# A change to a kernel

A Trainium2 kernel in raw Bass. Each change is traced through the code before it is run; then its result is given, and at the end why.

## The inputs

The reference program's inputs, by name, type and shape:

~~~text
x: float32 [32, 112, 256]
ctx_512: float32 [32, 375, 128]
g_xattn: float32 [1]
g_ffn: float32 [1]
L0_xattn_Wq: float32 [256, 1024]
L0_xattn_Wk: float32 [128, 1024]
L0_xattn_Wv: float32 [128, 1024]
L0_xattn_Wo: float32 [1024, 256]
L0_xattn_bo: float32 [256]
L0_ffn_router_w: float32 [256, 14]
L0_ffn_rms_w: float32 [14, 256]
L0_ffn_w1: float32 [14, 256, 512]
L0_ffn_w2: float32 [14, 512, 256]
L0_ffn_rms_w_s: float32 [2, 256]
L0_ffn_w1_s: float32 [2, 256, 512]
L0_ffn_w2_s: float32 [2, 512, 256]
~~~

## The kernel

This version passes the check below. Parts that the changes do not touch are left out, as marked.

~~~python
from contextlib import ExitStack
import numpy as np
import concourse.bass as bass
from concourse import mybir
ALU = mybir.AluOpType
ACT = mybir.ActivationFunctionType
F32 = mybir.dt.float32
F32R = mybir.dt.float32r
I32 = mybir.dt.int32
U32 = mybir.dt.uint32
AX = mybir.AxisListType.X
P = 128
# ... lines 13 to 19 left out
E, HID, TOPK, SHARED = 14, 512, 2, 2
# ... lines 21 to 28 left out
def apart(eng):
    eng.nop(nofuse=True)
# ... lines 31 to 137 left out
def attend(nc, io, sb, banks):
    with ExitStack() as ctx:
# ... lines 140 to 194 left out
        NJ = len(JOBS)
        OWN = 5
        FULL = range(NJ)
        LAST = range(OWN)
        FIRST = range(OWN, NJ)
        def job_index(p, k):
            return NJ * p + k + NJ - OWN
        KV1, XT, KV0 = 4, 5, 9
        Q = {u: k for k, (_, kind, u) in enumerate(JOBS) if kind == "q"}
        def kv_job(p, b):
            return job_index(p, KV1) if b else job_index(p - 1, KV0)
        def back(p, i, per_pair, first):
            if i >= 0:
                return p, i
            return None if first else (p - 1, i + per_pair)
        LN_P, LN2_P = 5, 7
        def second_norm(p, s, first):
            for b in range(2):
                for phase, after in (("add", 0), ("aggr", 1), ("roots", 3), ("apply", 6)):
                    t = H * b + 29 + after
                    if t == s:
                        yield phase, p, b
                    if t - 2 * H == s and not first:
                        yield phase, p - 1, b
        block = ctx.enter_context(nc.Block())
        def body_over_pairs(eng, body):
            body(0, FULL)
            with eng.Fori(1, PAIRS - 1) as p:
                body(p, FULL)
            body(PAIRS - 1, LAST)
        @block.sync
        def _(sp):
            def load_x(p):
                need(sp, x_normed, 2 * p)
                if not isinstance(p, int):
                    apart(sp)
                sp.dma_start(x_in[:], io["x"][bass.ds(2 * p, 2)].rearrange("b n d -> n b d")).then_inc(x_landed, 16)
            def load_kv(p, b):
                bi = 2 * p + b
                if not (isinstance(p, int) and p == 0):
                    need(sp, side_done, kv_job(p - 1, b) + 1)
                    apart(sp)
                need(sp, kv_lo_ready, bi - 1)
                apart(sp)
                src = io["ctx"][bass.ds(bi, 1)].rearrange("b (p c) d -> p (b c d)", c=MC)
                sp.dma_start(kv_in[:, b, :], src).then_inc(kv_landed[b], 16)
            def load_res(p, b):
                bi = 2 * p + b
                need(sp, x2_ready, bi - 1)
                apart(sp)
                src = io["x"][bass.ds(bi, 1)].rearrange("b n d -> n (b d)")
                sp.dma_start(x_res[:, b, :], src).then_inc(res_landed[b], 16)
            def load_expert(e):
                need(sp, we_step, WE_STEPS * e)
                apart(sp)
                w = we_in[:].unsqueeze(1)
                sp.dma_start(w[:, :, 0:2 * HID].rearrange("p o (k n) -> p (o k) n", k=2),
                             io["w1"][bass.ds(e, 1)].rearrange("o (k p) n -> p (o k) n", p=P)).then_inc(we_landed, 16)
                sp.dma_start(w[:, :, 2 * HID:].rearrange("p o (j n) -> p (o j) n", j=4),
                             io["w2"][bass.ds(e, 1)].rearrange("o (j p) n -> p (o j) n", p=P)).then_inc(we_landed, 16)
            def store_expert(e):
                sp.wait_ge(we_step, WE_STEPS * e + WE_STEPS)
                apart(sp)
                for i, q in enumerate(("hi", "lo")):
                    sp.dma_start(io["w_split"][bass.ds(e, 1), :, i, :].rearrange("o p n -> p (o n)"),
                                 we[q][:].bitcast(F32)).then_inc(we_stored, 16)
            def store(bi, b):
                sp.wait_ge(h_ready, 2 * bi + 2)
                apart(sp)
                sp.dma_start(io["x2_rows"][bass.ds(bi * N, N)], x2[:, b, :]).then_inc(x_stored[b], 16)
                sp.dma_start(io["h_rows"][bass.ds(bi * N, N)], hrow[:, b, :]).then_inc(h_stored[b], 16)
            load_x(0)
            load_kv(0, 0)
            for k in range(2):
                sp.dma_start(rms_all[:, :, k], io["rms_w"][:, k * P:(k + 1) * P].rearrange("e p -> p e"),
                             allow_slow_non_contiguous=True).then_inc(rms_landed, 16)
            load_kv(0, 1)
            load_res(0, 0)
            load_res(0, 1)
            empty = sb["fill"][:].unsqueeze(1).to_broadcast([P, SLOT_TILES, ROW])
# ... lines 275 to 285 stand in the diff
                    store(2 * p - 1, 1)
                if not last:
                    load_res(p + 1, 0)
                if not first and not last:
                    store_expert(p - 1)
                store(2 * p, 0)
            body_over_pairs(sp, body)
            store(B - 1, 1)
            sp.wait_ge(we_stored, 32 * E)
            sp.wait_ge(slots_filled, 16)
            for b in range(2):
                sp.wait_ge(x_stored[b], 16 * PAIRS)
                sp.wait_ge(h_stored[b], 16 * PAIRS)
        @block.gpsimd
        def _(pool):
            def split_context(p, b):
                bi = 2 * p + b
                pool.wait_ge(kv_landed[b], 16 * p + 16)
                need(pool, z_done, 4 * bi - 4)
                apart(pool)
                nc.gpsimd.tensor_copy(kv["hi"][:, b, :], kv_in[:, b, :]).then_inc(kv_hi_ready, 1)
                pool.wait_ge(kv_hi_ready, bi + 1)
                nc.gpsimd.tensor_tensor(kv["lo"][:, b, :], kv_in[:, b, :], kv["hi"][:, b, :].bitcast(F32),
                                        ALU.subtract).then_inc(kv_lo_ready, 1)
            def add_bias(p, b):
                pool.wait_ge(res_landed[b], 16 * p + 16)
                nc.gpsimd.tensor_tensor(x_res[:, b, :], x_res[:, b, :], sb["bo"][:], ALU.add).then_inc(res_ready, 1)
            def newton(r, sem, base):
                nc.gpsimd.tensor_tensor(r[:, 1, :], r[:, 2, :], r[:, 2, :], ALU.mult).then_inc(sem, 1)
                pool.wait_ge(sem, base + 1)
                nc.gpsimd.tensor_tensor(r[:, 1, :], r[:, 1, :], r[:, 0, :], ALU.mult).then_inc(sem, 1)
                pool.wait_ge(sem, base + 2)
                apart(pool)
                nc.gpsimd.tensor_scalar(r[:, 1, :], r[:, 1, :], -0.5, 1.5, ALU.mult, ALU.add).then_inc(sem, 1)
                pool.wait_ge(sem, base + 3)
                nc.gpsimd.tensor_tensor(r[:, 3, :], r[:, 2, :], r[:, 1, :], ALU.mult).then_inc(sem, 1)
            def ln_root(l):
                pool.wait_ge(ln_aggr, 2 * l + 2)
                apart(pool)
                nc.gpsimd.tensor_scalar(rs[:, 0, :], mv[:, :, 1], LN_EPS, None, ALU.add).then_inc(ln_pool, 1)
                pool.wait_ge(ln_act, 2 * l + 2)
                newton(rs, ln_pool, LN_P * l + 1)
            def ln2_root(bi):
                pool.wait_ge(ln2_aggr, bi + 1)
                apart(pool)
                nc.gpsimd.tensor_scalar(rs2[:, 0, 0:1], mv2[:, 1:2], LN_EPS, None, ALU.add).then_inc(ln2_pool, 1)
                nc.gpsimd.tensor_scalar(rs2[:, 0, 1:2], mv2[:, 1:2], 1 + RMS_EPS, LN_EPS * RMS_EPS,
                                        ALU.mult, ALU.add).then_inc(ln2_pool, 1)
                pool.wait_ge(ln2_act, 2 * bi + 2)
                newton(rs2, ln2_pool, LN2_P * bi + 2)
                pool.wait_ge(ln2_pool, LN2_P * bi + 6)
                nc.gpsimd.tensor_tensor(rs2[:, 1, 0:1], rs2[:, 3, 0:1], rs2[:, 0, 1:2], ALU.mult).then_inc(ln2_pool, 1)
            def split_expert(e):
                done = WE_STEPS * e
                pool.wait_ge(we_landed, 32 * e + 32)
                need(pool, we_stored, 32 * e)
                apart(pool)
                nc.gpsimd.tensor_copy(rms_e[:], rms_all[:, bass.ds(e, 1), :].rearrange("p e k -> p (e k)")).then_inc(we_step, 1)
                pool.wait_ge(we_step, done + 1)
                apart(pool)
                for k in range(2):
                    half = we_in[:, k * HID:(k + 1) * HID]
                    nc.gpsimd.tensor_scalar(half, half, rms_e[:, k:k + 1], None, ALU.mult).then_inc(we_step, 1)
                pool.wait_ge(we_step, done + 3)
                apart(pool)
                for k in range(2):
                    at = slice(k * 2 * HID, (k + 1) * 2 * HID)
                    nc.gpsimd.tensor_copy(we["hi"][:, at], we_in[:, at]).then_inc(we_step, 1)
                pool.wait_ge(we_step, done + 5)
                apart(pool)
                for k in range(2):
                    at = slice(k * 2 * HID, (k + 1) * 2 * HID)
                    nc.gpsimd.tensor_tensor(we["lo"][:, at], we_in[:, at], we["hi"][:, at].bitcast(F32),
                                            ALU.subtract).then_inc(we_step, 1)
            ln_root(0)
            pool.wait_ge(rms_landed, 32)
            def body(p, jobs):
                first = isinstance(p, int) and p == 0
                split_context(p, 0)
                add_bias(p, 0)
                if XT in jobs:
                    ln_root(p + 1)
                if XT in jobs and not first:
                    split_expert(p - 1)
                split_context(p, 1)
                if not first:
# ... lines 372 to 377 left out
        def _(pe):
# ... lines 379 to 453 left out
            def body(p, jobs):
                first = isinstance(p, int) and p == 0
                for s in range(2 * H):
                    scores(p, s // H, s % H)
                    if (s - 1) % 4 < MC and (quad := back(p, (s - 1) // 4 - 2, 8, first)):
# ... lines 459 to 462 left out
                    if head := back(p, s - 3, 2 * H, first):
                        turn(*head)
                    if quad := back(p, (s - 1) // 4 - 3, 8, first):
# ... lines 466 to 477 left out
        def _(act):
# ... lines 479 to 522 left out
            def body(p, jobs):
                first = isinstance(p, int) and p == 0
                nc.scalar.preload_act_table_set("natural_log_exp_and_others")
                for s in range(2 * H):
                    if head := back(p, s - 4, 2 * H, first):
                        turned(*head)
                    exps(p, s)
                    if s % 2 == 0 and (head := back(p, s - 1, 2 * H, first)):
                        norm(*head)
                    if s % 4 == MC and (quad := back(p, s // 4 - 2, 8, first)):
# ... lines 533 to 538 left out
                    for phase, q, b in second_norm(p, s, first):
# ... lines 540 to 552 left out
        def _(dve):
# ... lines 554 to 591 left out
            def ln_aggregate(l):
                dve.wait_ge(ln_stat, 2 * l + 2)
                apart(dve)
# ... lines 595 to 611 left out
            def ln2_aggregate(p, b):
                dve.wait_ge(ln2_stat, 2 * p + b + 1)
                apart(dve)
# ... lines 615 to 627 left out
            def body(p, jobs):
                first = isinstance(p, int) and p == 0
                for s in range(2 * H):
                    norms = list(second_norm(p, s, first))
# ... lines 632 to 635 left out
                    if head := back(p, s - 4, 2 * H, first):
                        turned(*head)
                    if head := back(p, s - 1, 2 * H, first):
                        norm(*head)
                    if s % 4 == MC and (quad := back(p, s // 4 - 2, 8, first)):
# ... lines 641 to 681 left out
def route(nc, io, sb, banks):
    with ExitStack() as ctx:
# ... lines 684 to 711 left out
        code_made, step, exp_done = sem("code_made"), sem("route_step"), sem("gate_exp_done")
# ... lines 713 to 721 left out
        def _(sp):
# ... lines 723 to 730 left out
            def body(g, b, i=None):
                if i is not None or g > 1:
                    sp.wait_ge(l_ready, g - 1)
                    apart(sp)
                sp.dma_start(h_in[:, b, :, :], rows[:, bass.ds(g, 1), :, :].rearrange("p g t d -> p (g t) d")
# ... lines 736 to 745 left out
        def _(pe):
# ... lines 747 to 755 left out
            def logits(g, b):
                pe.wait_ge(hT_lo_ready, 2 * g + 2)
                at = bass.ds(4 * P * g, 4 * P)
# ... lines 759 to 763 left out
                apart(pe)
# ... lines 765 to 781 left out
        def _(act):
            def body(g, b, i=None):
                for k in range(2):
                    act.wait_ge(turned, 2 * g + k + 1)
                    nc.scalar.copy(hT["hi"][:, k, bass.ds(4 * P * g, 4 * P)], banks[2 * b + k][:, :]).then_inc(hT_hi_ready, 1)
# ... lines 787 to 795 left out
        def _(dve):
            def logits(g, b):
# ... lines 798 to 802 left out
                apart(dve)
                inv = h_in[:, b, :, D:D + 1].to_broadcast([P, 4, E])
                nc.vector.tensor_tensor(logit[:, bass.ds(4 * g, 4), :],
# ... lines 806 to 811 left out
            def body(g, b, i=None):
                for k in range(2):
                    at = bass.ds(4 * P * g, 4 * P)
# ... lines 815 to 855 left out
            nc.vector.scalar_tensor_tensor(out=rowsum[:], in0=top[0][:], scalar=TOP_EPS, in1=top[1][:], op0=ALU.add,
                                           op1=ALU.add).then_inc(step, 1)
            dve.wait_ge(step, n + 1)
            nc.vector.reciprocal(rowsum[:], rowsum[:]).then_inc(step, 1)
            dve.wait_ge(step, n + 2)
            for k in range(TOPK):
                nc.vector.scalar_tensor_tensor(out=weight[k][:], in0=top[k][:], scalar=sb["tanh_g"][:, 1:2],
                                               in1=rowsum[:], op0=ALU.mult, op1=ALU.mult).then_inc(step, 1)
            for m, (_, dst, src, scale) in enumerate(weight_parts()):
                dve.wait_ge(w_hi, m + 1)
                nc.vector.scalar_tensor_tensor(out=dst["lo"], in0=src, scalar=scale, in1=dst["hi"].bitcast(F32),
                                               op0=ALU.mult, op1=ALU.subtract).then_inc(w_lo, 1)
            dve.wait_ge(step, n + 4)
            dve.wait_ge(w_lo, 6)
def plan(nc, io, sb, banks):
    with ExitStack() as ctx:
        def buf(name, shape, dt=F32):
            return ctx.enter_context(nc.sbuf_tensor(name, shape, dt))
        def sem(name):
            return ctx.enter_context(nc.semaphore(name))
        both = buf("both", [P, TILES, E])
        ones = buf("ones", [P, P])
        above = buf("above", [P, P])
        smaller = buf("smaller", [P, E, E])
        scan = [buf(f"scan{i}", [P, TILES, E]) for i in range(2)]
        pos = buf("pos", [P, TILES, E])
        count = buf("count", [P, E])
        count_i = buf("count_i", [P, E], I32)
        tiles = buf("tiles", [P, E])
        weighed = buf("weighed", [P, E, E])
        offset = buf("offset", [P, E])
        slot = buf("slot", [P, TILES, TOPK])
        tile_i = buf("tile_i", [1, SLOT_TILES], I32)
        tile_f = buf("tile_f", [1, SLOT_TILES])
        begun = buf("begun", [1, SLOT_TILES, E])
        owner = buf("owner", [1, SLOT_TILES])
        free_f = buf("free_f", [1, E])
        consts, step, counted, meta_ok = sem("plan_consts"), sem("plan_step"), sem("counted"), sem("meta_ok")
        block = ctx.enter_context(nc.Block())
        @block.gpsimd
        def _(pool):
            nc.gpsimd.memset(ones[:], 1.0).then_inc(consts, 1)
            nc.gpsimd.memset(above[:], 1.0).then_inc(consts, 1)
            pool.wait_ge(consts, 2)
            nc.gpsimd.affine_select(out=above[:], in_=above[:], compare_op=ALU.is_ge, fill=0.0, base=-1,
                                    pattern=[[1, P]], channel_multiplier=-1).then_inc(consts, 1)
            nc.gpsimd.memset(smaller[:], 1.0).then_inc(consts, 1)
            pool.wait_ge(consts, 4)
            nc.gpsimd.affine_select(out=smaller[:], in_=smaller[:], compare_op=ALU.is_ge, fill=0.0, base=-1,
                                    pattern=[[1, E], [-1, E]], channel_multiplier=0).then_inc(consts, 1)
            nc.gpsimd.iota(tile_i[:], pattern=[[1, SLOT_TILES]], base=0, channel_multiplier=0).then_inc(consts, 1)
            for k in range(TOPK):
                nc.gpsimd.iota(sb["meta"][:, :, k, 0].bitcast(I32), pattern=[[P, TILES]], base=0,
                               channel_multiplier=1).then_inc(meta_ok, 1)
            pool.wait_ge(meta_ok, 2)
        @block.tensor
        def _(pe):
            pe.wait_ge(consts, 3)
            pe.wait_ge(step, 1)
            for lhs, bank in ((above, banks[0]), (ones, banks[1])):
                nc.tensor.matmul(bank[:, 0:TILES * E], lhs[:], both[:].rearrange("p t e -> p (t e)"), start=True,
                                 stop=True).then_inc(counted, 1)
        @block.vector
        def _(dve):
            def by_tile(t):
                return t[:].unsqueeze(1).to_broadcast([P, TILES, E])
            nc.vector.tensor_tensor(both[:], sb["pick0"][:], sb["pick1"][:], ALU.add).then_inc(step, 1)
            for k in range(TOPK):
                nc.vector.tensor_copy(sb["meta"][:, :, k, 1], sb[f"weight{k}"][:]).then_inc(step, 1)
            dve.wait_ge(consts, 6)
            nc.vector.tensor_copy(tile_f[:], tile_i[:]).then_inc(step, 1)
            nc.vector.memset(scan[0][:, 0:1, :], 0.0).then_inc(step, 1)
            dve.wait_ge(counted, 2)
            total = banks[1][:, 0:TILES * E].rearrange("p (t e) -> p t e", e=E)
            nc.vector.tensor_copy(scan[0][:, 1:TILES, :], total[:, 0:TILES - 1, :]).then_inc(step, 1)
            nc.vector.tensor_reduce(count[:], total.rearrange("p t e -> p e t"), AX, ALU.add).then_inc(step, 1)
            dve.wait_ge(step, 7)
            nc.vector.tensor_scalar(count[:], count[:], float(P - 1), None, ALU.add).then_inc(step, 1)
            dve.wait_ge(step, 8)
            nc.vector.tensor_copy(count_i[:], count[:]).then_inc(step, 1)
# ... lines 936 to 942 stand in the diff
            dve.wait_ge(step, 12)
            nc.vector.tensor_reduce(offset[:], weighed[:], AX, ALU.add).then_inc(step, 1)
            dve.wait_ge(step, 13)
            nc.vector.tensor_tensor(begun[:], tile_f[:].unsqueeze(2).to_broadcast([1, SLOT_TILES, E]),
                                    offset[0:1, :].unsqueeze(1).to_broadcast([1, SLOT_TILES, E]), ALU.is_ge
                                    ).then_inc(step, 1)
            dve.wait_ge(step, 14)
            nc.vector.tensor_reduce(owner[:], begun[:], AX, ALU.add).then_inc(step, 1)
            dve.wait_ge(step, 15)
            nc.vector.tensor_scalar(owner[:], owner[:], -1.0, None, ALU.add).then_inc(step, 1)
            dve.wait_ge(step, 16)
            nc.vector.tensor_copy(sb["expert_of"][:], owner[:]).then_inc(step, 1)
            nc.vector.tensor_scalar(tile_f[:], owner[:], float(RING), -float(RING), ALU.is_ge, ALU.mult).then_inc(step, 1)
            nc.vector.tensor_scalar(free_f[:], offset[0:1, :], 1.0, None, ALU.add).then_inc(step, 1)
            dve.wait_ge(step, 19)
            nc.vector.tensor_tensor(owner[:], owner[:], tile_f[:], ALU.add).then_inc(step, 1)
            nc.vector.tensor_copy(sb["free_at"][:], free_f[:]).then_inc(step, 1)
            dve.wait_ge(step, 20)
            nc.vector.tensor_copy(sb["ring_of"][:], owner[:]).then_inc(step, 1)
            n, src = 22, 0
            for shift in (1, 2, 4, 8, 16):
                old, new = scan[src], scan[1 - src]
                dve.wait_ge(step, n)
                nc.vector.tensor_tensor(new[:, shift:, :], old[:, shift:, :], old[:, 0:TILES - shift, :], ALU.add
                                        ).then_inc(step, 1)
                nc.vector.tensor_copy(new[:, 0:shift, :], old[:, 0:shift, :]).then_inc(step, 1)
                n, src = n + 2, 1 - src
            dve.wait_ge(step, n)
            nc.vector.tensor_tensor(pos[:], scan[src][:], banks[0][:, 0:TILES * E].rearrange("p (t e) -> p t e", e=E),
                                    ALU.add).then_inc(step, 1)
            nc.vector.tensor_scalar(offset[:], offset[:], float(P), None, ALU.mult).then_inc(step, 1)
            dve.wait_ge(step, n + 2)
            nc.vector.tensor_tensor(pos[:], pos[:], by_tile(offset), ALU.add).then_inc(step, 1)
            dve.wait_ge(step, n + 3)
            for k in range(TOPK):
                nc.vector.tensor_tensor(scan[k][:], pos[:], sb[f"pick{k}"][:], ALU.mult).then_inc(step, 1)
            for k in range(TOPK):
                dve.wait_ge(step, n + 4 + k)
                nc.vector.tensor_reduce(slot[:, :, k], scan[k][:], AX, ALU.add).then_inc(step, 1)
            dve.wait_ge(step, n + 7)
            nc.vector.tensor_copy(sb["slot"][:], slot[:]).then_inc(step, 1)
            dve.wait_ge(step, n + 8)
def shared_experts(nc, io, sb, banks):
    with ExitStack() as ctx:
        def buf(what, shape, dt=F32):
            return ctx.enter_context(nc.sbuf_tensor("shared_" + what, shape, dt))
        def sem(what):
            return ctx.enter_context(nc.semaphore("shared_" + what))
        w1 = {q: sb["w1s_" + q] for q in ("hi", "lo")}
        w2 = {q: sb["w2s_" + q] for q in ("hi", "lo")}
        hs = buf("silu", [P, 2, 4 * P])
        hid = {q: buf("hid_" + q, [P, 2, 4, 4 * P], F32R) for q in ("hi", "lo")}
        hT = {q: sb["hT_" + q] for q in ("hi", "lo")}
        acc = buf("acc", [P, TILES, D])
        rows = buf("rows", [P, 2, 4, TOPK, ROW])
        h_done, silu_done, hid_hi, hid_lo = sem("h_done"), sem("silu_done"), sem("hid_hi"), sem("hid_lo")
        o_done, acc_done = sem("o_done"), sem("acc_done")
        index = buf("index", [P, 2, 4, TOPK], U32)
        acc_landed, out_stored = sem("acc_landed"), sem("out_stored")
        rows_landed = [sem(f"rows_landed{b}") for b in range(2)]
        rows_sent = [sem(f"rows_sent{b}") for b in range(2)]
        meta_set = sem("meta_set")
        H_BANK, O_BANK = banks[0:4], banks[4:8]
        def loop_over_groups(eng, body):
            body(0)
            with eng.Fori(1, GROUPS) as g:
                body(g)
        block = ctx.enter_context(nc.Block())
        @block.sync
        def _(sp):
            x2 = io["x2_rows"].rearrange("(t p) d -> p t d", p=P)
            h = io["h_rows"].rearrange("(t p) d -> p t d", p=P)
            out = io["out"][0:TOK].rearrange("(t p) d -> p t d", p=P)
            sp.dma_start(acc[:], x2).then_inc(acc_landed, 16)
            sp.dma_start(io["out"][TOK:TOK + P], sb["fill"][:, 0:D]).then_inc(out_stored, 16)
            def load_rows(g, b):
                for k in range(TOPK):
                    sp.dma_start(rows[:, b, :, k, 0:D], h[:, bass.ds(4 * g, 4), 0:D]).then_inc(rows_landed[b], 16)
            load_rows(0, 0)
            load_rows(1, 1)
            load_experts(sp, io, sb, range(EARLY))
            def store_sums(g):
                sp.wait_ge(acc_done, 8 * g + 8)
                sp.dma_start(out[:, bass.ds(4 * g, 4), :], acc[:, bass.ds(4 * g, 4), :]).then_inc(out_stored, 16)
# ... lines 1027 to 1035 left out
        def _(pool):
            def body(g, b, i=None):
                before = g // 2 if i is None else i
                pool.wait_ge(rows_landed[b], 32 * before + 32)
                apart(pool)
                nc.gpsimd.tensor_copy(rows[:, b, :, :, D:ROW], sb["meta"][:, bass.ds(4 * g, 4), :, :]).then_inc(meta_set, 1)
                nc.gpsimd.tensor_copy(index[:, b, :, :], sb["slot"][:, bass.ds(4 * g, 4), :]).then_inc(meta_set, 1)
                pool.wait_ge(meta_set, 2 * g + 2)
                apart(pool)
                for t in range(4):
                    for k in range(TOPK):
                        nc.gpsimd.indirect_dma_start(io["sorted"], bass.IndirectOffsetOnAxis(ap=index[:, b, t, k:k + 1], axis=0),
# ... lines 1048 to 1057 left out
        def _(pe):
            products = [("hi", "hi"), ("lo", "hi"), ("hi", "lo")]
            def hidden(g, e):
                item = 2 * g + e
                for j in range(4):
                    if not (isinstance(g, int) and item == 0):
                        pe.wait_ge(silu_done, 4 * (item - 1) + j + 1)
                    for n, (k, (w, h)) in enumerate((k, q) for k in range(2) for q in products):
                        last = nc.tensor.matmul(H_BANK[j][:, :], w1[w][:, e, k, j * P:(j + 1) * P],
                                                hT[h][:, k, bass.ds(4 * P * g, 4 * P)], start=n == 0, stop=n == 5)
# ... lines 1068 to 1103 left out
        def _(dve):
            def accumulate(item, g, e):
                for t in range(4):
# ... lines 1107 to 1110 left out
                    tile_ = acc[:, bass.ds(4 * g + t, 1), :].rearrange("p t d -> p (t d)")
# ... lines 1112 to 1127 left out
    for e in experts:
        sp.dma_start(sb["weights"][:, e % RING, :, :].bitcast(F32), io["w_split"][e]).then_inc(sb["w_landed"][e], 16)
def routed_experts(nc, io, sb, banks):
    with ExitStack() as ctx:
        def buf(name, shape, dt=F32):
            return ctx.enter_context(nc.sbuf_tensor("routed_" + name, shape, dt))
        def sem(name):
            return ctx.enter_context(nc.semaphore("routed_" + name))
        weights, expert_of, ring_of, free_at = sb["weights"], sb["expert_of"], sb["ring_of"], sb["free_at"]
        meta = buf("meta", [P, SLOT_TILES, 2])
        h_in = buf("h_in", [P, 2, D])
        hT = {q: buf("hT_" + q, [P, 2, 2, P], F32R) for q in ("hi", "lo")}
        hs = buf("silu", [P, 2, HID])
        hidT = {q: buf("hidT_" + q, [P, 2, 4, P], F32R) for q in ("hi", "lo")}
        y = buf("y", [P, 2, D])
        index = buf("index", [P, 2], U32)
        h_landed = [sem(f"h_landed{b}") for b in range(2)]
        meta_landed, w_ready = sem("meta_landed"), sem("w_ready")
        h_turned, hT_hi, hT_lo = sem("h_turned"), sem("hT_hi"), sem("hT_lo")
        hid_done, silu_ready, hid_turned = sem("hid_done"), sem("silu_ready"), sem("hid_turned")
        hidT_hi, hidT_lo = sem("hidT_hi"), sem("hidT_lo")
        index_set = sem("index_set")
        o_done, y_ready, y_added = sem("o_done"), sem("y_ready"), sem("y_added")
        HT_BANK, H_BANK, T_BANK, O_BANK = banks[0:2], banks[2:4], banks[4:6], banks[6:8]
        rows = io["sorted"].rearrange("(t p) d -> p t d", p=P)
        products = [("hi", 0), ("lo", 0), ("hi", 1)]
        def loop_over_tiles(eng, body):
            body(0, 0, 0)
            body(1, 1, 0)
            with eng.Fori(1, SLOT_TILES // 2 - 1) as i:
                body(2 * i, 0, i)
                body(2 * i + 1, 1, i)
            body(SLOT_TILES - 2, 0, SLOT_TILES // 2 - 1)
            body(SLOT_TILES - 1, 1, SLOT_TILES // 2 - 1)
        def early(t, n):
            return isinstance(t, int) and t < n
        def final(t, n):
            return isinstance(t, int) and t >= SLOT_TILES - n
        block = ctx.enter_context(nc.Block())
        @block.sync
        def _(sp):
            load_experts(sp, io, sb, range(EARLY, 2))
            for b in range(2):
                sp.wait_ge(h_landed[b], 16)
            sp.dma_start(meta[:], rows[:, :, D:ROW]).then_inc(meta_landed, 16)
            load_experts(sp, io, sb, range(2, RING))
            for e in range(RING):
                sp.wait_ge(sb["w_landed"][e], 16)
                sp.nop(nofuse=True).then_inc(w_ready, 1)
            for e in range(RING, E):
                gone = sp.value_load(free_at[0:1, e - RING + 1:e - RING + 2], min_val=1, max_val=SLOT_TILES + 1)
                sp.wait_ge(o_done, gone)
                apart(sp)
                load_experts(sp, io, sb, [e])
                sp.wait_ge(sb["w_landed"][e], 16)
                sp.nop(nofuse=True).then_inc(w_ready, 1)
        @block.gpsimd
        def _(pool):
            pool.wait_ge(meta_landed, 16)
            def body(t, b, i):
                nc.gpsimd.tensor_copy(index[:, b:b + 1], meta[:, bass.ds(t, 1), 0].bitcast(U32)).then_inc(index_set, 1)
                pool.wait_ge(index_set, t + 1)
                pool.wait_ge(y_ready, t + 1)
                if not early(t, 1):
                    pool.wait_ge(y_added, 16 * t)
                apart(pool)
                nc.gpsimd.indirect_dma_start(io["out"], bass.IndirectOffsetOnAxis(ap=index[:, b:b + 1], axis=0), y[:, b, :], None,
                                             compute_op=ALU.add).then_inc(y_added, 16)
            loop_over_tiles(pool, body)
            pool.wait_ge(y_added, 16 * SLOT_TILES)
        @block.tensor
        def _(pe):
            def turn_rows(t, b, i):
                pe.wait_ge(h_landed[b], 16 * i + 16)
                if not early(t, 2):
                    pe.wait_ge(hT_lo, t - 1)
                for k in range(2):
                    last = nc.tensor.transpose(HT_BANK[b][:, k * P:(k + 1) * P], h_in[:, b, k * P:(k + 1) * P],
                                               sb["ident"][:])
                last.then_inc(h_turned, 1)
# ... lines 1208 to 1216 stand in the diff
                for n, (k, (a, lo)) in enumerate((k, q) for k in range(2) for q in products):
                    last = nc.tensor.matmul(H_BANK[b][:, :], hT[a][:, b, k, :], part(slot, lo, slice(k * HID, (k + 1) * HID)),
                                            start=n == 0, stop=n == 5)
                last.then_inc(hid_done, 1)
            def turn_hidden(t, b):
                pe.wait_ge(silu_ready, t + 1)
                if not early(t, 2):
                    pe.wait_ge(hidT_lo, t - 1)
                for j in range(4):
                    last = nc.tensor.transpose(T_BANK[b][:, j * P:(j + 1) * P], hs[:, b, j * P:(j + 1) * P], sb["ident"][:])
                last.then_inc(hid_turned, 1)
            def output(t, b):
                slot = pe.value_load(ring_of[0:1, bass.ds(t, 1)], min_val=0, max_val=RING - 1)
                pe.wait_ge(hidT_lo, t + 1)
                if not early(t, 2):
                    pe.wait_ge(y_ready, t - 1)
                for n, (j, (a, lo)) in enumerate((j, q) for j in range(4) for q in products):
                    at = slice(2 * HID + j * D, 2 * HID + (j + 1) * D)
                    last = nc.tensor.matmul(O_BANK[b][:, 0:D], hidT[a][:, b, j, :], part(slot, lo, at),
                                            start=n == 0, stop=n == 11)
                last.then_inc(o_done, 1)
            def body(t, b, i):
                hidden(t, b)
                if not final(t, 1):
                    turn_rows(t + 1, 1 - b, i + b)
                if not early(t, 1):
                    output(t - 1, 1 - b)
                turn_hidden(t, b)
            pe.nop(nofuse=True).then_inc(o_done, 1)
            turn_rows(0, 0, 0)
            loop_over_tiles(pe, body)
            output(SLOT_TILES - 1, 1)
        @block.scalar
        def _(act):
            def load_rows(t, b):
                act.dma_start(h_in[:, b, :], rows[:, bass.ds(t, 1), 0:D].rearrange("p t d -> p (t d)")).then_inc(h_landed[b], 16)
            load_rows(0, 0)
            load_rows(1, 1)
            def rows_hi(t, b):
                act.wait_ge(h_turned, t + 1)
                if not early(t, 2):
                    act.wait_ge(hid_done, t - 1)
                nc.scalar.copy(hT["hi"][:, b, :, :], HT_BANK[b][:, 0:D].rearrange("p (k n) -> p k n", k=2)).then_inc(hT_hi, 1)
            def hidden_hi(t, b):
                act.wait_ge(hid_turned, t + 1)
                if not early(t, 2):
                    act.wait_ge(o_done, t)
                nc.scalar.copy(hidT["hi"][:, b, :, :], T_BANK[b][:, :].rearrange("p (j n) -> p j n", j=4)).then_inc(hidT_hi, 1)
            def body(t, b, i):
                if not final(t, 1):
                    rows_hi(t + 1, 1 - b)
                act.wait_ge(hid_done, t + 1)
                if not early(t, 2):
                    act.wait_ge(hid_turned, t - 1)
                nc.scalar.activation(hs[:, b, :], H_BANK[b][:, :], ACT.Silu).then_inc(silu_ready, 1)
                if not final(t, 2):
                    act.wait_ge(h_turned, t + 1)
                    apart(act)
                    load_rows(t + 2, b)
                hidden_hi(t, b)
            rows_hi(0, 0)
            loop_over_tiles(act, body)
# ... lines 1279 to 1285 stand in the diff
                dve.wait_ge(hidT_hi, t + 1)
                nc.vector.tensor_tensor(hidT["lo"][:, b, :, :], T_BANK[b][:, :].rearrange("p (j n) -> p j n", j=4),
                                        hidT["hi"][:, b, :, :].bitcast(F32), ALU.subtract).then_inc(hidT_lo, 1)
            def scale(t, b):
                if early(t, 1):
                    dve.wait_ge(meta_landed, 16)
                dve.wait_ge(o_done, t + 2)
                if not early(t, 2):
                    dve.wait_ge(y_added, 16 * t - 16)
                apart(dve)
                nc.vector.tensor_scalar(y[:, b, :], O_BANK[b][:, 0:D], meta[:, bass.ds(t, 1), 1], None, ALU.mult
                                        ).then_inc(y_ready, 1)
            def body(t, b, i):
                if not final(t, 1):
                    rows_lo(t + 1, 1 - b)
                if not early(t, 1):
                    scale(t - 1, 1 - b)
                hidden_lo(t, b)
            rows_lo(0, 0)
            loop_over_tiles(dve, body)
            scale(SLOT_TILES - 1, 1)
def mix(nc, io, sb, banks):
    with ExitStack() as ctx:
        sb["w_landed"] = [ctx.enter_context(nc.semaphore(f"expert{e}_landed")) for e in range(E)]
        at = EARLY * 2 * WSIZE
        for name, shape in (("hT_hi", [P, 2, TOK]), ("hT_lo", [P, 2, TOK]),
                            ("w1s_hi", [P, SHARED, 2, HID]), ("w1s_lo", [P, SHARED, 2, HID]),
                            ("w2s_hi", [P, SHARED, 4, D]), ("w2s_lo", [P, SHARED, 4, D])):
            sb[name] = nc.alloc_sbuf_tensor_at("beside_" + name, shape, F32R, offset=sb["weights_at"] + 4 * at)
            at += int(np.prod(shape[1:]))
        assert at <= RING * 2 * WSIZE
        route(nc, io, sb, banks)
        plan(nc, io, sb, banks)
        shared_experts(nc, io, sb, banks)
        routed_experts(nc, io, sb, banks)
def scratch(nc, io):
    for name, shape in (("x2_rows", (TOK, D)), ("h_rows", (TOK, HW_ROW)), ("sorted", (SLOT_TILES * P, ROW)),
                        ("w_split", (E, P, 2, WSIZE))):
        if name not in io:
            io[name] = nc.dram_tensor(name, shape, F32).ap()
def build(nc, io):
    scratch(nc, io)
    with ExitStack() as ctx:
        def keep(name, shape, dt=F32):
            return ctx.enter_context(nc.sbuf_tensor("keep_" + name, shape, dt))
        sb = {n: keep(n, s, dt) for n, s, dt in KEPT}
        banks = [ctx.enter_context(nc.psum_tensor(f"bank{i}", [P, 512], F32)) for i in range(8)]
        with ExitStack() as ctx2:
            for n, s, dt in SHARED_BUFS:
                if n not in sb:
                    sb[n] = ctx2.enter_context(nc.sbuf_tensor("attend_" + n, s, dt))
            fuse_weights(nc, io, sb, banks)
            attend(nc, io, sb, banks)
        for n, s, dt in MIX_BUFS:
            sb[n] = keep(n, s, dt)
            if n == "weights":
                sb["weights_at"] = nc.sbuf_base - 4 * RING * 2 * WSIZE
        mix(nc, io, sb, banks)
KEPT = [("ident", [P, P], F32), ("tanh_g", [P, 2], F32), ("fill", [P, ROW], F32)]
MIX_BUFS = [("weights", [P, RING, 2, WSIZE], F32R), ("pick0", [P, TILES, E], F32), ("pick1", [P, TILES, E], F32),
            ("ring_of", [1, SLOT_TILES], I32), ("free_at", [1, E], I32), ("weight0", [P, TILES], F32), ("weight1", [P, TILES], F32), ("meta", [P, TILES, TOPK, 2], F32),
            ("slot", [P, TILES, TOPK], U32), ("expert_of", [1, SLOT_TILES], I32)]
NAMES = [("x", "x"), ("ctx", "ctx_512"), ("g_xattn", "g_xattn"), ("g_ffn", "g_ffn"), ("Wq", "L0_xattn_Wq"),
         ("Wk", "L0_xattn_Wk"), ("Wv", "L0_xattn_Wv"), ("Wo", "L0_xattn_Wo"), ("bo", "L0_xattn_bo"),
         ("router_w", "L0_ffn_router_w"), ("rms_w", "L0_ffn_rms_w"), ("w1", "L0_ffn_w1"), ("w2", "L0_ffn_w2"),
         ("rms_w_s", "L0_ffn_rms_w_s"), ("w1_s", "L0_ffn_w1_s"), ("w2_s", "L0_ffn_w2_s")]
def kernel(**inputs):
    import concourse.bacc as bacc
    from concourse.bass_utils import run_bass_kernel_spmd
    nc = bacc.Bacc("TRN2", target_bir_lowering=False, num_devices=1)
    arrays, io = {}, {}
    for short, name in NAMES:
        a = np.ascontiguousarray(inputs[name])
        arrays["in_" + short] = a
        io[short] = nc.dram_tensor("in_" + short, a.shape, mybir.dt.from_np(a.dtype), kind="ExternalInput").ap()
    io["out"] = nc.dram_tensor("out", (TOK + P, D), F32, kind="ExternalOutput").ap()
    build(nc, io)
    r = run_bass_kernel_spmd(nc, [arrays], core_ids=[0])
    return r.results[0]["out"][0:TOK].reshape(B, N, D)
~~~

## The check

Each version is built for the chip and then run in the instruction-level simulator with its race detector on. The run must end, and the outputs must be finite and agree with the reference within bounds. A version can fail by a data race, a semaphore race, a deadlock, NaN or inf, wrong values, a read of memory that it has not written, or a refusal by the build. The simulator fills memory that was never written with NaN and refuses most reads of bytes that still belong to an earlier tile. The race detector takes semaphore waits and drains, with what follows from them, as order. Queue order serves between TensorE's matmuls and transposes, except in the row-tile case below; on another engine it does not order a compute instruction's write after an earlier compute instruction's read, whatever the distance. It also counts as data races, when nothing orders them, two engines on one PSUM bank and 32-partition quadrant, reads included; two matmuls from different row tiles of one tiling mode into one bank and quadrant; and two Pool instructions in which different Q7 cores both read or both write the same 16 partitions, the cores being counted from each operand's start partition. A wait on an engine's compute instruction covers its earlier compute instructions. Most reads of SBUF or PSUM bytes last written under another tensor's name are refused, padding included.

## Change 1, to the kernel above

~~~diff
--- before.py
+++ after.py
@@ -275,11 +275,11 @@
             sp.dma_start(io["sorted"].rearrange("(t p) d -> p t d", p=P), empty).then_inc(slots_filled, 16)
             def body(p, jobs):
                 first, last = isinstance(p, int) and p == 0, XT not in jobs
-                if not first and not last:
-                    load_expert(p - 1)
                 if not last:
                     load_x(p + 1)
                     load_kv(p + 1, 0)
+                    if not first:
+                        load_expert(p - 1)
                     load_kv(p + 1, 1)
                 if not first:
                     load_res(p, 1)
@@ -936,7 +936,7 @@
             dve.wait_ge(step, 9)
             nc.vector.tensor_scalar(count_i[:], count_i[:], 7, None, ALU.arith_shift_right).then_inc(step, 1)
             dve.wait_ge(step, 10)
-            nc.vector.tensor_copy(tiles[:], count_i[:]).then_inc(step, 1)
+            nc.vector.tensor_scalar(tiles[:], count_i[:], 1.0, None, ALU.max).then_inc(step, 1)
             dve.wait_ge(step, 11)
             nc.vector.tensor_tensor(weighed[:], smaller[:], tiles[:].unsqueeze(1).to_broadcast([P, E, E]), ALU.mult
                                     ).then_inc(step, 1)
@@ -1208,9 +1208,7 @@
             def part(slot, lo, cols):
                 return weights[:, bass.ds(slot, 1), lo, cols].rearrange("p s n -> p (s n)")
             def hidden(t, b):
-                e = pe.value_load(expert_of[0:1, bass.ds(t, 1)], min_val=0, max_val=E - 1)
                 slot = pe.value_load(ring_of[0:1, bass.ds(t, 1)], min_val=0, max_val=RING - 1)
-                pe.wait_ge(w_ready, e + 1)
                 pe.wait_ge(hT_lo, t + 1)
                 if not early(t, 2):
                     pe.wait_ge(silu_ready, t - 1)
@@ -1279,7 +1277,10 @@
         @block.vector
         def _(dve):
             def rows_lo(t, b):
+                e = dve.value_load(expert_of[0:1, bass.ds(t, 1)], min_val=0, max_val=E - 1)
+                dve.wait_ge(w_ready, e + 1)
                 dve.wait_ge(hT_hi, t + 1)
+                apart(dve)
                 nc.vector.tensor_tensor(hT["lo"][:, b, :, :], HT_BANK[b][:, 0:D].rearrange("p (k n) -> p k n", k=2),
                                         hT["hi"][:, b, :, :].bitcast(F32), ALU.subtract).then_inc(hT_lo, 1)
             def hidden_lo(t, b):
~~~

### Trace

1. The diff, in order.
- Hunk 1, SP in `attend`: `load_expert(p - 1)` moves behind `load_x(p + 1)` and `load_kv(p + 1, 0)`. It touches `we_in`, `we_landed`, `x_in`, `kv_in[:, 0]`.
- Hunk 2, DVE in `plan`: `tiles` becomes max(`count_i`, 1.0) instead of a copy.
- Hunk 3, PE in `routed_experts`: `hidden` loses its load of `expert_of` and its wait on `w_ready`.
- Hunk 4, DVE: `rows_lo` gains that load, that wait and an `apart`.

2. Hunk 1, same set of loads? The old guard was not first and not last; the new nesting gives the same, so body 1 loads expert 0. `load_expert` keeps its own waits, so `we_in` is guarded as before. `load_kv(p+1, 0)` keeps its own waits too.

3. Hunk 1, a cycle? Pool body p runs `split_context(p, 0)`, `add_bias(p, 0)`, `ln_root(p+1)`, `split_expert(p-1)`, `split_context(p, 1)`. At p = 3, `load_kv(4, 0)` has bi = 8 and needs `kv_lo_ready` 7; `split_context(3, 0)` gives bi + 1 = 7 before `split_expert(2)`. It also needs `side_done` at kv_job(3, 0) + 1, job 9 of PE body 2, again ahead of `split_expert(2)`. `load_x(4)` needs `x_normed` 6, the x of pair 3, whose `ln_root(3)` is in Pool body 2.

4. Does `load_kv(p+1, 1)` still come after the expert load? It needs `kv_lo_ready` 2p + 2, from `split_context(p, 1)`, which is behind `split_expert(p-1)` on Pool. The expert load precedes it on SP, so no cycle. Placing it one line later would have closed one. The second-norm calls on Pool are left out; the printed `store(2 * p - 1, 1)` in body p fits norms of pair p−1 running in body p, so job 9 of body p−1 needs only older ones.

5. Hunk 2, legality: int32 SBUF input, fp32 SBUF output, fp32 immediate. The Trainium skill (VectorE) says integers are converted to fp32 inside, exact below 2^24; tile counts are tiny. One increment replaces one increment, so steps 11, 12 and on keep their numbers. `tiles` is written before `weighed` under the same wait.

6. Do more tiles overflow SLOT_TILES? With M full tiles of assignments in all, the old worst case is M + floor(127·14/128) = M + 13. One empty expert now gives M + floor(127·13/128) + 1 = M + 13. More empty experts give no more than that. The worst case does not grow; the constant itself is left out. An empty expert's tile holds prefilled rows, as tail tiles already do.

7. Hunks 3 and 4, are weights still ordered before matmuls? SP waits `w_landed[e]`, then its nop increments `w_ready`; DVE waits e + 1, then the subtract increments `hT_lo`; PE `hidden(t)` waits `hT_lo` t + 1. `output(t)` follows `hidden(t)` on PE. The chain holds for every t, including tile 0 through `rows_lo(0, 0)` and the last through `rows_lo(SLOT_TILES - 1)`.

8. Who writes `expert_of` before DVE loads it? `plan` writes it on DVE and ends on `dve.wait_ge(step, n + 8)`; two blocks later it is read, by another engine already in the old code. Nothing overwrites it here. The index t matches `ring_of` use on PE.

9. Can DVE stall for ever? In DVE body t, `rows_lo(t+1)` now waits ahead of `scale(t-1)` and `hidden_lo(t)`. Say tile t + 1 starts expert e ≥ RING. SP needs `o_done` ≥ offset[e−RING+1] + 1. With DVE held, PE can finish `hidden(t)` (its `hT_lo` came in body t−1) and `output(t-1)`: `hidT_lo` t came from `hidden_lo(t-1)`, and `y_ready` t−2 from `scale(t-3)`. So `o_done` reaches t + 1, counting the initial nop. offset[e] = t + 1, and each expert now owns at least one tile, so offset[e−RING+1] ≤ t + 1 − (RING−1) ≤ t. The demand is at most t + 1 and is met. RING exceeds 2 by `range(2, RING)`.

10. ACT in that state: `hidden_hi(t-1)` needs only `o_done` t−1, reached by `output(t-3)`. SP's first RING increments wait on no DVE work. `w_ready` has one incrementing engine, in sequence, so no semaphore race appears.

11. Weighing: the riskiest new access is the matmul on `weights` without its own wait; `nc.vector.tensor_tensor(hT["lo"]...).then_inc(hT_lo, 1)` behind the new wait closes it. The stall on DVE closes by the count in step 9. A clean run is forecast.

Verdict before the run: it passes the check (chance of passing: 88 in 100).

### Result

The version passed the check. It also gave the right result on a Trainium2 chip.

## Why change 1 passed

A near version deadlocked:

~~~text
DeadlockException: Deadlock detected!
simulate(): machine quiescent with 21 timeline(s) still parked — deadlock:
  core 0 I-1814: parked on SemWait { wait: SyncWait { sync_type: semaphore, id: 149, ant_name: Some("pT_lo"), wait_mode: sem_ge_reg, wait_value: None, wait_reg: Some("PE_tmp_1753") }, receive_overhead_ns: 29 }
  core 0 I-3304: parked on SemWait { wait: SyncWait { sync_type: semaphore, id: 138, ant_name: Some("ln2_pool"), wait_mode: sem_ge_reg, wait_value: None, wait_reg: Some("Activation_tmp_3301") }, receive_overhead_ns: 8 }
[cut]
~~~

From that version to this one:

~~~diff
--- before.py
+++ after.py
@@ -279,7 +279,7 @@
                     load_x(p + 1)
                     load_kv(p + 1, 0)
+                    if not first:
+                        load_expert(p - 1)
                     load_kv(p + 1, 1)
-                if not first and not last:
-                    load_expert(p - 1)
                 if not first:
                     load_res(p, 1)
~~~

The easiest place to break is SP's order in `attend`. Pool's body runs `split_expert(p - 1)` before `split_context(p, 1)`, and `split_expert` waits on `we_landed`. SP's `load_kv(p + 1, 1)` needs `kv_lo_ready` at 2p + 2, the value that `split_context(p, 1)` gives. So `load_expert(p - 1)` must stand before that load on SP, and this version puts it there.

The near version puts it after. At p = 1, `load_kv(2, 1)` needs `kv_lo_ready` 4, due from `split_context(1, 1)`. That sits behind `split_expert(0)`, which waits for `we_landed` 32, and SP's loads for it sit behind `load_kv(2, 1)`. This cycle follows from the printed code.

The message shows PE parked on `pT_lo` and Activation on `ln2_pool`. Pool increments `ln2_pool` in `ln2_root`, whose call is left out and likely lies behind the stuck `split_expert`. The printed part names neither SP's nor Pool's wait, so the two ends of the cycle come from the code, not from the message.

The one new wait, `dve.wait_ge(w_ready, e + 1)`, holds because `ALU.max` with 1.0 gives every expert a tile, keeping the slot release at or below t + 1.

The trace in hindsight. The forecast was right. Step 4 decided the order in `attend`: it found that `load_kv(p+1, 1)` needs 2p + 2 from behind `split_expert(p-1)`, and foresaw the near version's cycle with "Placing it one line later would have closed one". Step 9 closed the DVE stall, and its counts hold.

Step 3 is false in "`load_x(4)` needs `x_normed` 6": `need(sp, x_normed, 2 * p)` gives 8 for p = 4. Pair 3 and `ln_root(3)` in Pool body 2 are right, so its conclusion stands. Step 10's "needs only `o_done` t−1" leaves out `act.wait_ge(hid_turned, t + 1)`, which for tile t−1 is met by `turn_hidden(t-1)` in PE body t−1, so that conclusion stands too.

Step 4 on the second norms, step 6 on `SLOT_TILES` and the prefilled rows, and step 9 on RING rested on left-out lines. The pass settles these for the inputs run.

To carry over. When a load moves within an in-order queue that also carries loads gated on a consumer's progress, check the consumer's order of work: the moved load must not sit behind one whose gate lies after the work that needs it.
